# A change to a kernel

A Trainium2 kernel in raw Bass. Each change is traced through the code before it is run; then its result is given, and at the end why.

## The inputs

The reference program's inputs, by name, type and shape:

~~~text
x: float32 [4, 512, 512]
ctx_2048: float32 [4, 1024, 512]
mask_BxS2_bk0: bool [4, 1024]
g_xattn: float32 [2]
g_ffn: float32 [2]
L0_ffn_router_w: float32 [8, 512]
L0_ffn_wg: float32 [8, 512, 512]
L0_ffn_wu: float32 [8, 512, 512]
L0_ffn_wd: float32 [8, 512, 512]
L1_xattn_Wq: float32 [512, 512]
L1_xattn_bq: float32 [512]
L1_xattn_Wk: float32 [512, 512]
L1_xattn_bk: float32 [512]
L1_xattn_Wv: float32 [512, 512]
L1_xattn_bv: float32 [512]
L1_xattn_Wo: float32 [512, 512]
L1_xattn_bo: float32 [512]
L1_ffn_w1: float32 [8, 512, 2048]
L1_ffn_b1: float32 [8, 2048]
L1_ffn_w2: float32 [8, 2048, 512]
L1_ffn_b2: float32 [8, 512]
~~~

## The kernel

This version passes the check below. Parts that the changes do not touch are left out, as marked.

~~~python
from contextlib import ExitStack
import concourse.bass as bass
from concourse import mybir
F32 = mybir.dt.float32
BF16 = mybir.dt.bfloat16
ACT = mybir.ActivationFunctionType
ALU = mybir.AluOpType
AX_X = mybir.AxisListType.X
P = 128
B, S, D = 4, 512, 512
T = 1024
KC = D // P
NH, HD = 16, 32
VW = 3 * HD
# ... lines 15 to 22 left out
def context_phase(nc, sem, ctx, wk, bk, wv, keys_dram, values_dram, ident, ctxN, ctxT, x, xres, moments,
# ... lines 24 to 28 left out
    with ExitStack() as c:
        sb = lambda name, shape, dt: c.enter_context(nc.sbuf_tensor(name, shape, dt))
# ... lines 31 to 33 left out
        kst = sb("c_kst", [P, 2, 2, 512], BF16)
        vst = sb("c_vst", [P, 2, NH, VW], BF16)
# ... lines 36 to 47 left out
        ones_set = sem("c_ones_set")
# ... lines 49 to 57 left out
        with nc.Block() as block:
# ... lines 59 to 117 left out
            def _(act):
# ... lines 119 to 122 left out
                def copy(j):
                    for u in (0, 2):
                        act.wait_ge(xposed, j * QD + u + 1)
                        nc.scalar.copy(copy_view(j, u), psT[:, 0, :, :]).then_inc(even_copied, 1)
# ... lines 127 to 139 left out
                act.wait_ge(ones_set, 1)
# ... lines 141 to 159 left out
            def _(dve):
                def split(j, par):
                    for u in range(QD):
                        dve.wait_ge(hi_done, j * QD + u + 1)
                        hi, lo = split_views(j, par, u)
                        nc.vector.tensor_tensor(lo, rows32[:, par, u, :], hi, ALU.subtract).then_inc(lo_done, 1)
                def copy(j):
                    for u in (1, 3):
                        dve.wait_ge(xposed, j * QD + u + 1)
                        nc.vector.tensor_copy(copy_view(j, u), psT[:, 1, :, :]).then_inc(odd_copied, 1)
                def evacuate(q):
                    for k in range(QD):
                        dve.wait_ge(hi_out, q * 8 + k + 1)
                        nc.vector.scalar_tensor_tensor(kst[:, k % 2, 1, :], psG[:, k, :], bias[:, k:k + 1],
                                                       kst[:, k % 2, 0, :], ALU.add, ALU.subtract).then_inc(lo_out, 1)
                    for k in range(QD):
                        dve.wait_ge(hi_out, q * 8 + k + 5)
                        nc.vector.tensor_tensor(vst[:, k % 2, :, HD:2 * HD],
                                                psG[:, k, :].rearrange("p (h w) -> p h w", h=NH),
                                                vst[:, k % 2, :, 0:HD], ALU.subtract).then_inc(lo_out, 1)
                dve.sem_inc(odd_copied, 1)
                dve.sem_inc(lo_out, 4)
# ... lines 182 to 243 left out
def readout_phase(nc, sem, mask, gates, ident, ctxN, ctxT, xres, moments):
    SC = float(D) ** -0.5
    TC = T // P
    with ExitStack() as c:
        sb = lambda name, shape, dt: c.enter_context(nc.sbuf_tensor(name, shape, dt))
# ... lines 249 to 258 left out
        probs = sb("a_probs", [P, 2, T], F32)
        ppair = sb("a_ppair", [P, 2, 2, T], BF16)
        pT = sb("a_pT", [P, 2, 2 * TC, P], BF16)
        nmax = sb("a_nmax", [P, NT], F32)
# ... lines 263 to 277 left out
        scored = sem("a_scored")
        masked = sem("a_masked")
        maxed = sem("a_maxed")
        expd = sem("a_expd")
# ... lines 282 to 289 left out
        with nc.Block() as block:
# ... lines 291 to 301 left out
            def _(act):
# ... lines 303 to 306 left out
                def x_copy(t, par):
                    act.wait_ge(xposed, t + 3)
                    act.wait_ge(scored, t + 1)
                    nc.scalar.copy(xT[:, par, :, :], psX[:, :, :]).then_inc(xcopied, 1)
                def exponentials(t, par):
                    act.wait_ge(maxed, t + 1)
                    nc.scalar.activation(probs[:, par, :], probs[:, par, :], ACT.Exp,
                                         bias=nmax[:, bass.ds(t, 1)], accum_out=sums[:, bass.ds(t, 1)]).then_inc(expd, 1)
                    act.wait_ge(expd, t + 1)
                    act.wait_ge(pposed, t + 1)
                    nc.scalar.copy(ppair[:, par, 0, :], probs[:, par, :]).then_inc(phi_done, 1)
# ... lines 318 to 329 left out
                act.sem_inc(xcopied, 1)
                act.sem_inc(p_hi_copied, 1)
# ... lines 332 to 347 left out
            def _(dve):
                def normalise(t):
                    if not (isinstance(t, int) and t == 0):
                        dve.wait_ge(xlo_done, t)
                    nc.vector.tensor_scalar(xn[:, :], xres[:, bass.ds(t, 1), :].rearrange("p o d -> p (o d)"),
                                            moments[:, bass.ds(t, 1), 0], rstd[:, bass.ds(t, 1)],
                                            ALU.subtract, ALU.mult).then_inc(normed, 1)
                def x_lo(t, par):
                    dve.wait_ge(xhi_done, t + 1)
                    nc.vector.tensor_tensor(xpair[:, par, 1, :], xn[:, :], xpair[:, par, 0, :],
                                            ALU.subtract).then_inc(xlo_done, 1)
                def mask_and_max(t, par, b):
                    dve.wait_ge(scored, t + 3)
# ... lines 361 to 366 left out
                    nc.vector.tensor_reduce(nmax[:, bass.ds(t, 1)], probs[:, par, :], AX_X, ALU.max,
                                            negate=True).then_inc(maxed, 1)
                def p_lo(t, par):
                    dve.wait_ge(phi_done, t + 1)
                    nc.vector.tensor_tensor(ppair[:, par, 1, :], probs[:, par, :], ppair[:, par, 0, :],
                                            ALU.subtract).then_inc(plo_done, 1)
# ... lines 373 to 400 left out
                for s, n in ((xposed, 2), (scored, 2), (masked, 2), (pposed, 2), (p_lo_copied, 1), (readout, 2), (updated, 1)):
                    dve.sem_inc(s, n)
# ... lines 403 to 430 left out
            def _(pe):
# ... lines 432 to 438 left out
                def scores(t, par, b):
                    pe.wait_ge(xcopied, t + 2)
                    pe.wait_ge(masked, t + 1)
                    for h in range(2):
                        n = 0
                        for ra, rb in ((0, 0), (0, 1), (1, 0)):
                            for k in range(KC):
                                last = nc.tensor.matmul(psS[:, par, h * 512:(h + 1) * 512], xT[:, par, ra * KC + k, :],
                                                        ctxT[:, rb * KC + k, bass.ds(b * T + h * 512, 512)],
                                                        start=(n == 0), stop=(n == 3 * KC - 1))
                                n += 1
                    last.then_inc(scored, 1)
# ... lines 451 to 489 left out
def router_phase(nc, sem, router_w, weights, ident, xres, moments, wT, scales, expert_of, place, dispatch_dram):
    NS = NT + E - 1
    with ExitStack() as c:
        sb = lambda name, shape, dt: c.enter_context(nc.sbuf_tensor(name, shape, dt))
# ... lines 494 to 501 left out
        upper = sb("r_upper", [P, P], BF16)
# ... lines 503 to 553 left out
        above, slot, ended, mine = carve(0, E, NT), carve(1, NT, E), carve(2, NS, E), carve(3, NS, E)
        picked = w32[:, 1, 0, 0:NS * E].rearrange("p (n k) -> p n k", k=E)
        with nc.Block() as block:
# ... lines 557 to 605 left out
            def _(act):
# ... lines 607 to 644 left out
                for s, n in ((q_cast, 2), (xcopied, 1), (w_copied, 1)):
                    act.sem_inc(s, n)
# ... lines 647 to 657 left out
            def _(dve):
# ... lines 659 to 673 left out
                def normalise(t, j):
                    dve.wait_ge(x_lo, t + 1)
                    v.tensor_scalar(xn[:, j, :], xres[:, bass.ds(t, 1), :].rearrange("p o d -> p (o d)"),
                                    moments[:, bass.ds(t, 1), 0], rstd[:, bass.ds(t, 1)],
                                    ALU.subtract, ALU.mult).then_inc(normed, 1)
                def quantise(t, j):
# ... lines 680 to 691 left out
                    v.tensor_tensor(xpair[:, j, 1, :], xn[:, j, :], xpair[:, j, 0, :], ALU.subtract).then_inc(x_lo, 1)
# ... lines 693 to 702 left out
                for s, n in ((summed, 3), (mean_ready, 1), (cast, 3), (x_lo, 2), (w_xposed, 3), (xposed, 2), (judged, 2),
                             (logits_ready, 1)):
                    dve.sem_inc(s, n)
                dve.wait_ge(consts, CONSTS)
                dve.wait_ge(router_hi, 1)
                v.tensor_tensor(rpair[:, 1, :], rows[:, :], rpair[:, 0, :], ALU.subtract).then_inc(router_lo, 1)
# ... lines 709 to 728 left out
                upto = scan[0]
# ... lines 730 to 745 left out
                v.tensor_copy(place[:, :], placef[:, :]).then_inc(placed, 1)
# ... lines 747 to 762 left out
            def _(pe):
# ... lines 764 to 818 left out
                nc.tensor.matmul(psC[:, 0, 0:P], upper[:, :], cols, start=True, stop=True)
                nc.tensor.matmul(psC[:, 1, 0:P], onesb[:, :], cols, start=True, stop=True).then_inc(counted, 1)
def mixture_phase(nc, sem, ident, wT, scales, expert_of, dispatch_dram, mixture_dram):
    NS = NT + E - 1
    with ExitStack() as c:
        sb = lambda name, shape, dt: c.enter_context(nc.sbuf_tensor(name, shape, dt))
# ... lines 825 to 837 left out
        psG = c.enter_context(nc.psum_tensor("m_psG", [P, 2, 2, D], F32))
        psX = c.enter_context(nc.psum_tensor("m_psX", [P, 2 * KC, P], BF16))
        psH = c.enter_context(nc.psum_tensor("m_psH", [P, 2 * KC, P], BF16))
        psY = c.enter_context(nc.psum_tensor("m_psY", [P, 2, D], F32))
# ... lines 842 to 854 left out
        with nc.Block() as block:
            @block.sync
            def _(sp):
                def load(j, slot):
                    sp.wait_ge(xposed, j + 1)
                    sp.wait_ge(coef_ready, j + 1)
                    sp.dma_start(rows[:, slot, :].bitcast(F32), rows_v[bass.ds(j, 1)].rearrange("o p d -> p (o d)")).then_inc(loaded[slot], 16)
# ... lines 862 to 864 left out
                for i in range(2):
                    sp.sem_inc(stored[i], 16)
# ... lines 867 to 879 left out
            def _(act):
# ... lines 881 to 906 left out
                for s, n in ((xcopied, 1), (hcopied, 1)):
                    act.sem_inc(s, n)
# ... lines 909 to 920 left out
            def _(dve):
                v = nc.vector
                def coefficient(j, slot):
                    dve.wait_ge(loaded[slot], j // 4 * 16 + 16)
                    at = bass.ds(j, 1)
                    v.tensor_tensor(coef[:, at], rows[:, slot, D:D + 2].bitcast(F32), scales[:, 0, at], ALU.mult).then_inc(coef_ready, 1)
                def quantise(j, par):
# ... lines 928 to 930 left out
                    if not (isinstance(j, int) and j < 1):
# ... lines 932 to 950 left out
                def step(j, par, left, coef_too, slot):
                    if left >= 2:
                        quantise(j + 2, par)
                    if coef_too:
                        coefficient(j + 4, slot)
                    finish(j, par)
                for s, n in ((xposed, 4), (coef_ready, 4), (gated, 2), (prod_ready, 2), (hposed, 2), (lowered, 2), (scaled, 2), (q_cast, 2)):
                    dve.sem_inc(s, n)
# ... lines 959 to 968 left out
            def _(pe):
                def x_transposes(j, slot):
                    pe.wait_ge(loaded[slot], j // 4 * 16 + 16)
                    pe.wait_ge(xcopied, j + 1)
                    for k in range(KC):
                        last = nc.tensor.transpose(psX[:, k, :], rows[:, slot, k * P:(k + 1) * P], ident[:, :])
# ... lines 975 to 1016 left out
def gather_phase(nc, sem, place, gates, mixture_dram, xres, moments):
    with ExitStack() as c:
        sb = lambda name, shape, dt: c.enter_context(nc.sbuf_tensor(name, shape, dt))
# ... lines 1020 to 1023 left out
        with nc.Block() as block:
            @block.gpsimd
            def _(pool):
                for t in range(NT):
                    nc.gpsimd.indirect_dma_start(rows[:, t, :], None, mixture_dram[:, :],
                                                 bass.IndirectOffsetOnAxis(place[:, t:t + 1], 0)).then_inc(fetched[t], 16)
# ... lines 1030 to 1040 left out
HG = 4
KV_LOADS = 7
def load_keys_values(sp, b, g, keys_dram, values_dram, kst, vst, kv_loaded):
# ... lines 1044 to 1046 left out
    for i, r in enumerate((0, 0, 1)):
        for n in range(2):
            sp.dma_start(kst[i * HD:(i + 1) * HD, g, :, n * 512:(n + 1) * 512],
                         k_v[bb, g, n, r].rearrange("o d h t -> d (o h) t")).then_inc(kv_loaded[g], 16)
    sp.dma_start(vst[:, g, :, :, :].rearrange("p c h w -> p c (h w)"),
                 v_v[bb, g].rearrange("o p c n -> p (o c) n")).then_inc(kv_loaded[g], 16)
def query_phase(nc, wq, bq, wo, queries_dram, ident, xres, moments, woT, kst, ones_set, prefetch):
    queries_v = queries_dram.rearrange("b r (c p) s -> b c p r s", p=P)
    NTILE = 2 * QD + NT
    with ExitStack() as c:
        sb = lambda name, shape, dt: c.enter_context(nc.sbuf_tensor(name, shape, dt))
        sem = lambda name: c.enter_context(nc.semaphore(name))
# ... lines 1059 to 1066 left out
        xT = sb("q_xT", [P, 2, 2 * KC, S], BF16)
        qst = sb("q_qst", [P, 4, 2, S], BF16)
        psX = c.enter_context(nc.psum_tensor("q_psX", [P, 2, 2 * KC, P], BF16))
        psG = c.enter_context(nc.psum_tensor("q_psG", [P, 4, 512], F32))
# ... lines 1071 to 1087 left out
        with nc.Block() as block:
            @block.gpsimd
            def _(pool):
# ... lines 1091 to 1095 left out
                nc.gpsimd.memset(kst[3 * HD:, :, :, :], 1.0).then_inc(ones_set, 1)
            @block.sync
            def _(sp):
                for i, w in enumerate((wq, wo)):
# ... lines 1100 to 1103 left out
                for b in range(B):
                    for k in range(KC):
                        sp.wait_ge(lo_out, b * KC + k + 1)
                        sp.dma_start(queries_v[b, k], qst[:, k, :, :]).then_inc(stored[k], 16)
# ... lines 1108 to 1110 left out
            def _(act):
# ... lines 1112 to 1119 left out
                def copy(n):
                    act.wait_ge(xposed, n + 1)
                    if n >= 4 * QD:
                        act.wait_ge(gemm_done, ((n - 2 * QD) // QD - 1) * KC)
                    nc.scalar.copy(target(n), psX[:, 0, :, :]).then_inc(even_copied, 1)
                def evacuate(b):
                    for k in range(KC):
# ... lines 1127 to 1129 left out
                        nc.scalar.activation(qst[:, k, 0, :], psG[:, k, :], ACT.Identity,
# ... lines 1131 to 1141 left out
            def _(dve):
                def normalise(t):
                    if t >= 4:
                        dve.wait_ge(lo_done, t + 2 * QD - 3)
                    nc.vector.tensor_scalar(xn[:, t % 4, :], xres[:, t, :], moments[:, t, 0:1], rstd[:, t:t + 1],
                                            ALU.subtract, ALU.mult).then_inc(normed, 1)
                def split(n):
                    dve.wait_ge(hi_done, n + 1)
                    nc.vector.tensor_tensor(pair[:, n % 4, 1, :], source(n), pair[:, n % 4, 0, :],
                                            ALU.subtract).then_inc(lo_done, 1)
                def copy(n):
                    dve.wait_ge(xposed, n + 1)
                    if n >= 4 * QD:
                        dve.wait_ge(gemm_done, ((n - 2 * QD) // QD - 1) * KC)
                    nc.vector.tensor_copy(target(n), psX[:, 1, :, :]).then_inc(odd_copied, 1)
                def evacuate(b):
                    for k in range(KC):
                        dve.wait_ge(hi_out, b * KC + k + 1)
                        nc.vector.scalar_tensor_tensor(qst[:, k, 1, :], psG[:, k, :], bias[:, k:k + 1],
                                                       qst[:, k, 0, :], ALU.add, ALU.subtract).then_inc(lo_out, 1)
# ... lines 1162 to 1191 left out
                        if b > 0:
                            pe.wait_ge(lo_out, (b - 1) * KC + m + 1)
                        n = 0
                        for ra, rb in ((0, 0), (0, 1), (1, 0)):
                            for k in range(KC):
                                last = nc.tensor.matmul(psG[:, m, :], wqT[:, ra * KC + k, m * P:(m + 1) * P],
                                                        xT[:, b % 2, rb * KC + k, :], start=(n == 0), stop=(n == 3 * KC - 1))
                                n += 1
                        last.then_inc(gemm_done, 1)
                for n in range(NTILE):
                    transposes(n)
                    if n >= 4 * QD - 1 and n % QD == 3:
                        gemm((n - 4 * QD + 1) // QD)
                gemm(B - 1)
def attention_phase(nc, queries_dram, keys_dram, values_dram, mixed_dram, ident, kst, vst, kv_loaded, ones_set):
    SC = float(HD) ** -0.5
    KR, AR = 3 * HD, 3 * HD + 3
# ... lines 1209 to 1217 stand in the diff
    with ExitStack() as c:
# ... lines 1219 to 1236 stand in the diff
        max_scored, maxed = sem("t_max_scored"), sem("t_maxed")
# ... lines 1238 to 1271 stand in the diff
                def load(b, g):
                    bb = bass.ds(b, 1)
                    def put(dst, src):
                        sp.dma_start(dst, src).then_inc(loaded[g], 16)
                    for i, r in enumerate((0, 1, 0)):
                        put(qst[i * HD:(i + 1) * HD, g, :, :], q_v[bb, g, r].rearrange("o d h s -> d (o h) s"))
                    if not (isinstance(b, int) and b == 0):
                        load_keys_values(sp, b, g, keys_dram, values_dram, kst, vst, kv_loaded)
                def put_max(b, g):
                    sp.wait_ge(n_copied, b * G + g + 1)
                    sp.dma_start(qst[KR:AR, g, :, :].rearrange("r h (u s) -> r (h u) s", u=4),
                                 nrows[:, :]).then_inc(max_loaded[g], 16)
                def batch(b):
                    for h in range(NH):
                        if (h + 1) % G == 2:
                            b2, h2, _ = ahead(b, h + 1, 0, 4 * (MAXAHEAD - 1))
                            if within(b2, h2):
                                put_max(b2, h2 // G)
                        sp.wait_ge(copied_out, b * NH + h + 3)
# ... lines 1291 to 1297 stand in the diff
                for g in range(G):
                    load(0, g)
                put_max(0, 0)
                with sp.Fori(0, LAST) as b:
                    batch(b)
                batch(LAST)
                for i in range(2):
                    sp.wait_ge(stored[i], 16 * (B * NH // 2 + 1))
            @block.gpsimd
            def _(pool):
# ... lines 1308 to 1319 stand in the diff
                    for _, h, u in steps(b):
# ... lines 1321 to 1326 stand in the diff
            @block.scalar
# ... lines 1328 to 1353 stand in the diff
                        if u == 3:
                            copy_out(b, h)
                with act.Fori(0, LAST) as b:
                    batch(b)
# ... lines 1358 to 1418 stand in the diff
                    batch(b)
# ... lines 1420 to 1493 stand in the diff
def output_phase(nc, mixed_dram, rsum_dram, bv, bo, ident, xres, woT, x3_dram, gates, xeT, prefetch):
    PER = S // E
    parts_v = mixed_dram.rearrange("b r (c p) s -> b r p c s", p=P)
    sums_v = mixed_dram.rearrange("b r (h d) s -> b r h d s", d=HD)
    rsum_v = rsum_dram.rearrange("b (c g) s -> b g c s", g=P // HD)
    xe_v = xeT[:, :, :, :].rearrange("p r (f e) (b s) -> p f b r e s", e=P // PER, b=B)
    with ExitStack() as c:
        sb = lambda name, shape, dt: c.enter_context(nc.sbuf_tensor(name, shape, dt))
        sem = lambda name: c.enter_context(nc.semaphore(name))
        parts = sb("o_parts", [P, 2, 3, KC, S], F32)
        sums = sb("o_sums", [B * NH, S], F32)
        bias = sb("o_bias", [P, KC], F32)
        bob = sb("o_bob", [P, D], F32)
        cpair = sb("o_cpair", [P, 2, 2, KC, S], BF16)
        half = sb("o_half", [P, NT], F32)
        stats = sb("o_stats", [P, NT, 6], F32)
# ... lines 1510 to 1514 left out
        psG = c.enter_context(nc.psum_tensor("o_psG", [P, 4, D], F32))
        psX = c.enter_context(nc.psum_tensor("o_psX", [P, 2, 2 * KC, P], BF16))
# ... lines 1517 to 1529 left out
        with nc.Block() as block:
            @block.sync
            def _(sp):
# ... lines 1533 to 1537 left out
                def load_rsums(b):
                    for g in range(P // HD):
                        sp.dma_start(parts[g * HD:(g + 1) * HD, b % 2, 2, :, :],
                                     rsum_v[b:b + 1, g].to_broadcast([HD, KC, S])).then_inc(rsum_loaded[b % 2], 16)
                for b in range(B):
                    sp.dma_start(sums[b * NH:(b + 1) * NH, :], sums_v[b, 2, :, 0, :]).then_inc(sums_loaded, 16)
# ... lines 1544 to 1553 left out
                for b in range(B):
# ... lines 1555 to 1560 left out
                    sp.dma_start(x3_dram[b * S:(b + 1) * S, :].rearrange("(u p) d -> p u d", p=P),
# ... lines 1562 to 1609 left out
            def _(dve):
                def divide(b):
# ... lines 1612 to 1620 left out
                    for k in range(KC):
                        dve.wait_ge(c_hi, b * KC + k + 1)
                        nc.vector.scalar_tensor_tensor(cpair[:, b % 2, 1, k, :], parts[:, b % 2, 0, k, :], bias[:, k:k + 1],
                                                       cpair[:, b % 2, 0, k, :], ALU.add, ALU.subtract).then_inc(c_lo, 1)
# ... lines 1625 to 1638 left out
                def normalise(b):
                    dve.wait_ge(rstd_ready, b + 1)
                    for t in range(b * QD, (b + 1) * QD):
                        if t >= 4:
                            dve.wait_ge(lo_done, t - 3)
                        nc.vector.tensor_scalar(xn[:, t % 4, :], xres[:, t, :], mom[:, t, 0:1], rstd[:, t:t + 1],
                                                ALU.subtract, ALU.mult).then_inc(normed, 1)
                def x_low(b):
                    for t in range(b * QD, (b + 1) * QD):
                        dve.wait_ge(hi_done, t + 1)
                        nc.vector.tensor_tensor(xpair[:, t % 4, 1, :], xn[:, t % 4, :], xpair[:, t % 4, 0, :],
                                                ALU.subtract).then_inc(lo_done, 1)
# ... lines 1651 to 1697 left out
def expert_phase(nc, w1, b1, w2, b2, ident, x3_dram, gates, xeT, piece, w1_loaded, xres, out):
    F = w1.shape[2]
    FC = F // P
    G = FC // 2
    W = 4
    FB = F // W
    PER = S // E
# ... lines 1705 to 1709 left out
    with ExitStack() as c:
        sb = lambda name, shape, dt: c.enter_context(nc.sbuf_tensor(name, shape, dt))
        sem = lambda name: c.enter_context(nc.semaphore(name))
# ... lines 1713 to 1723 left out
        psG = c.enter_context(nc.psum_tensor("e_psG", [P, 4, 2, NTOK], F32))
        psO = c.enter_context(nc.psum_tensor("e_psO", [P, 2, D], F32))
        psB = c.enter_context(nc.psum_tensor("e_psB", [P, P], F32))
# ... lines 1727 to 1744 left out
        with nc.Block() as block:
            @block.sync
            def _(sp):
# ... lines 1748 to 1750 left out
                def load2(e, p):
                    if not (isinstance(e, int) and e == 0):
                        sp.wait_ge(w2_lo, (e - 1) * W + p + 1)
                    sp.dma_start(raw2(p), w2_v[bass.ds(e, 1), p].rearrange("o p c d -> p (o c) d")).then_inc(w2_loaded[p], 16)
                def load_x(e):
# ... lines 1756 to 1759 left out
                    sp.dma_start(b2b[:, :], b2[ee, :].to_broadcast([P, D])).then_inc(x_loaded, 16)
# ... lines 1761 to 1776 left out
                sp.sem_inc(stored, 32)
# ... lines 1778 to 1793 left out
            def _(act):
# ... lines 1795 to 1822 left out
                act.sem_inc(lifted, G)
# ... lines 1824 to 1834 left out
            def _(dve):
                def low1(e, p):
                    dve.wait_ge(w1_hi, e * W + p + 1)
                    nc.vector.tensor_tensor(half1(1, p), raw1(p), half1(0, p), ALU.subtract).then_inc(w1_lo, 1)
                def low2(e, p):
                    dve.wait_ge(w2_hi, e * W + p + 1)
                    nc.vector.tensor_tensor(half2(1, p), raw2(p), half2(0, p), ALU.subtract).then_inc(w2_lo, 1)
                def h_low(e, g):
                    dve.wait_ge(h_hi, e * G + g + 1)
                    nc.vector.tensor_tensor(hT[:, 1, 2 * g:2 * g + 2, :], g32[:, g % 2, :, :], hT[:, 0, 2 * g:2 * g + 2, :],
                                            ALU.subtract).then_inc(h_lo, 1)
# ... lines 1846 to 1851 left out
                def update(e):
                    dve.wait_ge(stored, e * 32 + 32)
                    dve.wait_ge(lowered, e * W + 2 * W)
                    for m in range(2):
                        dve.wait_ge(based, e * 2 + m + 3)
                        nc.vector.scalar_tensor_tensor(outs[:, m, :], psO[:, m, :], gates[:, 3:4], base[:, m, :],
# ... lines 1858 to 1874 left out
                for s, n in ((h_lo, 4), (based, 2), (updated, 2)):
                    dve.sem_inc(s, n)
# ... lines 1877 to 1883 left out
            def _(pe):
# ... lines 1885 to 1899 left out
                def lower(e, k):
# ... lines 1901 to 1906 left out
                    for m in range(2):
                        for i, (ra, rb) in enumerate(((0, 0), (0, 1), (1, 0))):
# ... lines 1909 to 1917 left out
                pe.sem_inc(lowered, W)
# ... lines 1919 to 1924 left out
def flamingo_kernel(nc, a, out):
# ... lines 1926 to 1935 left out
    def sem(name):
        used.append(nc.alloc_semaphore(name))
        return used[-1]
    with ExitStack() as c:
# ... lines 1940 to 1950 left out
        with ExitStack() as moe:
# ... lines 1952 to 1954 left out
            place = moe.enter_context(nc.sbuf_tensor("place", [P, NT], mybir.dt.int32))
# ... lines 1956 to 1958 left out
            gather_phase(nc, sem, place, gates, mixture_dram, xres, moments)
        nc.clear_and_free_semaphores(used)
        nc.all_engine_barrier()
        with ExitStack() as late:
            woT = late.enter_context(nc.sbuf_tensor("woT", [P, 2 * KC, D], BF16))
            with ExitStack() as slots:
                kst = slots.enter_context(nc.sbuf_tensor("kst", [3 * HD + 3, HG, HG, T], BF16))
                vst = slots.enter_context(nc.sbuf_tensor("vst", [P, HG, T // P, HG, VW], BF16))
                ones_set = slots.enter_context(nc.semaphore("ones_set"))
# ... lines 1968 to 2005 left out
~~~

## The check

Each version is built for the chip and then run in the instruction-level simulator with its race detector on. The run must end, and the outputs must be finite and agree with the reference within bounds. A version can fail by a data race, a semaphore race, a deadlock, NaN or inf, wrong values, a read of memory that it has not written, or a refusal by the build. The simulator fills memory that was never written with NaN and refuses most reads of bytes that still belong to an earlier tile.

## Change 1, to the kernel above

~~~diff
--- before.py
+++ after.py
@@ -1209,9 +1209,8 @@
     G = HG
     TC = T // P
     AHEAD, MAXAHEAD = 4, 6
-    ER, PR = 4, 8
-    HI_ON_DVE = (0, 2)
-    LO_ON_POOL = (0, 2, 3)
+    RING = 8
+    LO_ON_POOL = (0, 2)
     NLD = 3
     q_v = queries_dram.rearrange("b r (g h d) s -> b g r d h s", g=G, h=G)
     mixed_v = mixed_dram.rearrange("b r (h d) s -> b h r d s", h=NH)
@@ -1219,18 +1218,16 @@
         sb = lambda name, shape, dt: c.enter_context(nc.sbuf_tensor(name, shape, dt))
         sem = lambda name: c.enter_context(nc.semaphore(name))
         qst = sb("t_qst", [AR, G, G, S], BF16)
-        e32 = sb("t_e32", [P, ER, 2, S], F32)
-        probs = sb("t_probs", [P, PR, 2, 2, S], BF16)
+        e32 = sb("t_e32", [P, RING, 2, S], F32)
+        low = sb("t_low", [P, RING, 2, S], BF16)
         nmax = sb("t_nmax", [P, 2, G, 4], F32)
         nrest = sb("t_nrest", [P, G, 4], F32)
         nparts = sb("t_nparts", [P, P // (4 * G), G, 4], BF16)
         nrows = sb("t_nrows", [3 * 4 * G, P], BF16)
         ost = sb("t_ost", [VW, 2, S], F32)
-        psM = c.enter_context(nc.psum_tensor("t_psM", [P, 2, 512], F32))
-        psE = c.enter_context(nc.psum_tensor("t_psE", [P, 2, 2, S], F32))
+        psM = c.enter_context(nc.psum_tensor("t_psM", [P, 2, 2, 512], F32))
+        psE = c.enter_context(nc.psum_tensor("t_psE", [P, 2, S], F32))
         psO = c.enter_context(nc.psum_tensor("t_psO", [P, 2, S], F32))
-        psN = psM[:, 0, 0:P // 2].bitcast(BF16)
-        EARLY_BANKS = (psM[:, :, :], psE[:, 0, :, :], psE[:, 1, :, :])
         loaded = [sem(f"t_loaded{i}") for i in range(G)]
         max_loaded = [sem(f"t_max_loaded{i}") for i in range(G)]
         zeros_set = sem("t_zeros_set")
@@ -1238,34 +1235,56 @@
         n1_done, nrest_done, n2_done, n3_done = (sem("t_n1_done"), sem("t_nrest_done"), sem("t_n2_done"), sem("t_n3_done"))
         n_xposed, n_copied = sem("t_n_xposed"), sem("t_n_copied")
         scored, expd = sem("t_scored"), sem("t_expd")
-        hi_act, hi_dve = sem("t_hi_act"), sem("t_hi_dve")
         lo_dve, lo_pool = sem("t_lo_dve"), sem("t_lo_pool")
         mixed = sem("t_mixed")
         copied_out = sem("t_copied_out")
         stored = [sem(f"t_stored{i}") for i in range(2)]
         def upto(quarters, head, u):
             return head * len(quarters) + sum(q <= u for q in quarters)
-        HI_ON_ACT = tuple(u for u in range(4) if u not in HI_ON_DVE)
         LO_ON_DVE = tuple(u for u in range(4) if u not in LO_ON_POOL)
-        def wait_hi(eng, head, u):
-            dve = u in HI_ON_DVE
-            eng.wait_ge(hi_dve if dve else hi_act, upto(HI_ON_DVE if dve else HI_ON_ACT, head, u))
         def wait_lo(eng, head, u):
             pool = u in LO_ON_POOL
             eng.wait_ge(lo_pool if pool else lo_dve, upto(LO_ON_POOL if pool else LO_ON_DVE, head, u))
         def slot(h, u):
-            return (h * 4 + u) % PR
+            return (h * 4 + u) % RING
+        def upper(h, u):
+            return e32[:, slot(h, u), :, :].rearrange("p i s -> p (i s)").bitcast(BF16).rearrange(
+                "p (i s w) -> p i s w", i=2, w=2)[:, :, :, 1]
         def ahead(b, h, u, n):
             h, u = h + (u + n) // 4, (u + n) % 4
             return b + h // NH, h % NH, u
         def steps(b):
             return [(b, h, u) for h in range(NH) for u in range(4)]
         LAST = B - 1
-        EARLY = [(0, h, u) for h in range(MAXAHEAD) for u in range(4)]
+        EARLY = 4 * MAXAHEAD
+        GROUP = 4 * G
         def within(b, h):
             return not (isinstance(b, int) and b > LAST)
-        def max_group_ends(h, u):
-            return h % G == G - 1 and u == 3
+        def place_of_max(b, m):
+            after = (m - 2) // GROUP
+            return m + (max(0, after) if isinstance(b, int) and b == 0 else after)
+        def place_of_rows(k):
+            return (GROUP + 1) * k + GROUP + 2
+        def banks_of(place):
+            return psM[:, place % 2, :, :]
+        def rows_of(g):
+            return banks_of(place_of_rows(g))[:, 0, 0:P // 2].bitcast(BF16)
+        def wait_free(pe, b, place):
+            if isinstance(b, int) and b == 0 and place < 2:
+                return
+            k, other = divmod(place - 2 - GROUP - 2, GROUP + 1)
+            if other == 0 and not (isinstance(b, int) and b == 0 and k < 0):
+                pe.wait_ge(n_copied, b * G + k + 1)
+            else:
+                m = next(m for m in range(-2, place + 1) if place_of_max(b, m) == place - 2)
+                seen = b * 4 * NH + m + 1
+                pe.wait_ge(maxed, min(seen, B * 4 * NH) if isinstance(b, int) else seen)
+        def rows_due(b, h, u):
+            if h % G == 2 and u == 2:
+                b2, h2, _ = ahead(b, h, 0, 4 * (MAXAHEAD - 1))
+                if within(b2, h2):
+                    return b2, h2 // G
+            return None
         with nc.Block() as block:
             @block.sync
             def _(sp):
@@ -1291,7 +1310,7 @@
                         sp.dma_start(mixed_v[bass.ds(b, 1), h].rearrange("o r d s -> (o r) d s"),
                                      ost[:, h % 2, :]).then_inc(stored[h % 2], 16)
                         if h % G == G - 1 and not (isinstance(b, int) and b == LAST):
-                            sp.wait_ge(mixed, (b * NH + h) * 4 + 4 + PR)
+                            sp.wait_ge(mixed, (b * NH + h) * 4 + 4 + RING)
                             load(b + 1, h // G)
                 for i in range(2):
                     sp.sem_inc(stored[i], 16)
@@ -1308,12 +1327,29 @@
                 def halves(b, h, u):
                     head = b * NH + h
                     if u in LO_ON_POOL:
-                        wait_hi(pool, head, u)
-                        pool.wait_ge(expd, head * 4 + u + 1)
-                        nc.gpsimd.tensor_tensor(probs[:, slot(h, u), 1, :, :], e32[:, (h * 4 + u) % ER, :, :], probs[:, slot(h, u), 0, :, :],
+                        before = upto(LO_ON_DVE, head, u)
+                        if not (isinstance(before, int) and before == 0):
+                            pool.wait_ge(lo_dve, before)
+                        pool.wait_ge(expd, head * 8 + 2 * u + 2)
+                        nc.gpsimd.tensor_tensor(low[:, slot(h, u), :, :], e32[:, slot(h, u), :, :], upper(h, u),
                                                 ALU.subtract).then_inc(lo_pool, 1)
+                def max_parts(b, g):
+                    k = b * G + g
+                    pool.wait_ge(maxed, k * GROUP + GROUP)
+                    if not (isinstance(b, int) and b == 0 and g == 0):
+                        pool.wait_ge(n_xposed, k)
+                    m, zeros = nmax[:, g % 2, :, :], nparts[:, 3, :, :]
+                    nc.gpsimd.tensor_tensor(nparts[:, 0, :, :], m, zeros, ALU.subtract).then_inc(n1_done, 1)
+                    pool.wait_ge(n1_done, k + 1)
+                    nc.gpsimd.tensor_tensor(nrest[:, :, :], m, nparts[:, 0, :, :], ALU.subtract).then_inc(nrest_done, 1)
+                    pool.wait_ge(nrest_done, k + 1)
+                    nc.gpsimd.tensor_tensor(nparts[:, 1, :, :], nrest[:, :, :], zeros, ALU.subtract).then_inc(n2_done, 1)
+                    pool.wait_ge(n2_done, k + 1)
+                    nc.gpsimd.tensor_tensor(nparts[:, 2, :, :], nrest[:, :, :], nparts[:, 1, :, :],
+                                            ALU.subtract).then_inc(n3_done, 1)
                 nc.gpsimd.memset(nparts[:, :, :, :], 0.0).then_inc(zeros_set, 1)
                 pool.wait_ge(zeros_set, 1)
+                max_parts(0, 0)
                 for n in range(AHEAD):
                     halves(*ahead(0, 0, 0, n))
                 def batch(b):
@@ -1321,6 +1357,8 @@
                         b2, h2, u2 = ahead(b, h, u, AHEAD)
                         if within(b2, h2):
                             halves(b2, h2, u2)
+                        if u == 0 and (due := rows_due(b, h, 2)):
+                            max_parts(*due)
                 with pool.Fori(0, LAST) as b:
                     batch(b)
                 batch(LAST)
@@ -1328,26 +1366,31 @@
             def _(act):
                 def exponentials(b, h, u):
                     head = b * NH + h
-                    act.wait_ge(scored, head * 4 + u + 1)
-                    if not (isinstance(b, int) and b == 0 and h * 4 + u < ER):
-                        wait_lo(act, head + (u - ER) // 4, (u - ER) % 4)
-                    if u in HI_ON_DVE:
-                        nc.scalar.activation(e32[:, (h * 4 + u) % ER, :, :], psE[:, u % 2, :, :], ACT.Exp, scale=SC).then_inc(expd, 1)
-                    else:
-                        act.wait_ge(mixed, head * 4 + u + 1)
-                        nc.scalar.activation(probs[:, slot(h, u), 0, :, :], psE[:, u % 2, :, :], ACT.Exp, scale=SC).then_inc(hi_act, 1)
-                        nc.scalar.activation(e32[:, (h * 4 + u) % ER, :, :], psE[:, u % 2, :, :], ACT.Exp, scale=SC).then_inc(expd, 1)
+                    act.wait_ge(mixed, head * 4 + u + 1)
+                    for i in range(2):
+                        act.wait_ge(scored, head * 8 + 2 * u + i + 1)
+                        nc.scalar.activation(e32[:, slot(h, u), i, :], psE[:, i, :], ACT.Exp, scale=SC).then_inc(expd, 1)
+                def max_copy(b, g):
+                    k = b * G + g
+                    act.wait_ge(n_xposed, k + 1)
+                    if not (isinstance(b, int) and b == 0 and g == 0):
+                        pb, pg = (b, g - 1) if g else (b - 1, G - 1)
+                        act.wait_ge(max_loaded[pg], pb * 16 + 16)
+                    nc.scalar.copy(nrows[:, :], rows_of(g)[0:3 * G * 4, :]).then_inc(n_copied, 1)
                 def copy_out(b, h):
                     head = b * NH + h
-                    act.wait_ge(mixed, head * 4 + 4 + PR)
+                    act.wait_ge(mixed, head * 4 + 4 + RING)
                     act.wait_ge(stored[h % 2], b * 16 * (NH // 2) + h // 2 * 16 + 16)
                     nc.scalar.copy(ost[:, h % 2, :], psO[0:VW, h % 2, :]).then_inc(copied_out, 1)
                 act.sem_inc(copied_out, 2)
-                act.sem_inc(mixed, PR)
+                act.sem_inc(mixed, RING)
+                max_copy(0, 0)
                 for n in range(AHEAD):
                     exponentials(*ahead(0, 0, 0, n))
                 def batch(b):
                     for _, h, u in steps(b):
+                        if due := rows_due(b, h, u):
+                            max_copy(*due)
                         b2, h2, u2 = ahead(b, h, u, AHEAD)
                         if within(b2, h2):
                             exponentials(b2, h2, u2)
@@ -1358,61 +1401,28 @@
                 batch(LAST)
             @block.vector
             def _(dve):
-                def maximum(b, h, u, banks=EARLY_BANKS[0]):
-                    n = (b * NH + h) * 4 + u
-                    dve.wait_ge(max_scored, n + 1)
-                    nc.vector.tensor_reduce(nmax[:, h // G % 2, h % G, u:u + 1], banks.rearrange("p a t -> p (a t)"),
+                def maximum(b, h, u):
+                    m = 4 * h + u
+                    dve.wait_ge(max_scored, b * 4 * NH + m + 1)
+                    nc.vector.tensor_reduce(nmax[:, h // G % 2, h % G, u:u + 1],
+                                            banks_of(place_of_max(b, m)).rearrange("p a t -> p (a t)"),
                                             AX_X, ALU.max, negate=True).then_inc(maxed, 1)
-                def max_parts(b, g):
-                    k = b * G + g
-                    dve.wait_ge(maxed, k * 16 + 16)
-                    m = nmax[:, g % 2, :, :]
-                    if not (isinstance(b, int) and b == 0 and g == 0):
-                        dve.wait_ge(n_xposed, k)
-                    nc.vector.tensor_copy(nparts[:, 0, :, :], m).then_inc(n1_done, 1)
-                    dve.wait_ge(n1_done, k + 1)
-                    nc.vector.tensor_tensor(nrest[:, :, :], m, nparts[:, 0, :, :], ALU.subtract).then_inc(nrest_done, 1)
-                    dve.wait_ge(nrest_done, k + 1)
-                    nc.vector.tensor_copy(nparts[:, 1, :, :], nrest[:, :, :]).then_inc(n2_done, 1)
-                    dve.wait_ge(n2_done, k + 1)
-                    nc.vector.tensor_tensor(nparts[:, 2, :, :], nrest[:, :, :], nparts[:, 1, :, :],
-                                            ALU.subtract).then_inc(n3_done, 1)
-                def max_copy(b, g):
-                    k = b * G + g
-                    dve.wait_ge(n_xposed, k + 1)
-                    if not (isinstance(b, int) and b == 0 and g == 0):
-                        pb, pg = (b, g - 1) if g else (b - 1, G - 1)
-                        dve.wait_ge(max_loaded[pg], pb * 16 + 16)
-                    nc.vector.tensor_copy(nrows[:, :], psN[0:3 * G * 4, :]).then_inc(n_copied, 1)
-                def low(b, h, u):
+                def halves(b, h, u):
                     head = b * NH + h
-                    if u in HI_ON_DVE:
-                        dve.wait_ge(expd, head * 4 + u + 1)
-                        dve.wait_ge(mixed, head * 4 + u + 1)
-                        nc.vector.tensor_copy(probs[:, slot(h, u), 0, :, :], e32[:, (h * 4 + u) % ER, :, :]).then_inc(hi_dve, 1)
                     if u in LO_ON_DVE:
-                        wait_hi(dve, head, u)
-                        dve.wait_ge(expd, head * 4 + u + 1)
-                        nc.vector.tensor_tensor(probs[:, slot(h, u), 1, :, :], e32[:, (h * 4 + u) % ER, :, :], probs[:, slot(h, u), 0, :, :],
+                        dve.wait_ge(expd, head * 8 + 2 * u + 2)
+                        nc.vector.tensor_tensor(low[:, slot(h, u), :, :], e32[:, slot(h, u), :, :], upper(h, u),
                                                 ALU.subtract).then_inc(lo_dve, 1)
-                dve.wait_ge(zeros_set, 1)
-                for b, h, u in EARLY:
-                    maximum(b, h, u, EARLY_BANKS[(4 * h + u) % 3])
-                    if max_group_ends(h, u):
-                        max_parts(b, h // G)
-                        max_copy(b, h // G)
+                for m in range(EARLY):
+                    maximum(*ahead(0, 0, 0, m))
                 for n in range(AHEAD - 1):
-                    low(*ahead(0, 0, 0, n))
+                    halves(*ahead(0, 0, 0, n))
                 def batch(b):
                     for _, h, u in steps(b):
                         b2, h2, u2 = ahead(b, h, u, AHEAD - 1)
                         if within(b2, h2):
-                            low(b2, h2, u2)
-                        if h % G == 2 and u in (0, 2):
-                            b3, h3, _ = ahead(b, h, 0, 4 * (MAXAHEAD - 1))
-                            if within(b3, h3):
-                                (max_parts if u == 0 else max_copy)(b3, h3 // G)
-                        b2, h2, u2 = ahead(b, h, u, 4 * MAXAHEAD)
+                            halves(b2, h2, u2)
+                        b2, h2, u2 = ahead(b, h, u, EARLY)
                         if within(b2, h2):
                             maximum(b2, h2, u2)
                 with dve.Fori(0, LAST) as b:
@@ -1420,74 +1430,65 @@
                 batch(LAST)
             @block.tensor
             def _(pe):
-                def max_scores(b, h, u, banks=EARLY_BANKS[0], seen=None):
-                    n = (b * NH + h) * 4 + u
+                def max_scores(b, h, u):
+                    m = 4 * h + u
                     g = h // G
                     if h % G == 0 and u == 0:
                         pe.wait_ge(loaded[g], b * 16 * NLD + 16 * NLD)
                         pe.wait_ge(kv_loaded[g], b * 16 * KV_LOADS + 16 * KV_LOADS)
-                    seen = n if seen is None else seen
-                    if not (isinstance(seen, int) and seen <= 0):
-                        pe.wait_ge(maxed, seen)
+                    wait_free(pe, b, place_of_max(b, m))
                     for i in range(2):
-                        last = nc.tensor.matmul(banks[:, i, :], qst[0:KR, g, h % G, u * P:(u + 1) * P],
+                        last = nc.tensor.matmul(banks_of(place_of_max(b, m))[:, i, :], qst[0:KR, g, h % G, u * P:(u + 1) * P],
                                                 kst[0:KR, g, h % G, i * 512:(i + 1) * 512], start=True, stop=True)
                     last.then_inc(max_scored, 1)
-                def max_transpose(b, g, seen):
-                    k = b * G + g
-                    pe.wait_ge(n3_done, k + 1)
-                    pe.wait_ge(maxed, seen)
-                    nc.tensor.transpose(psN, nparts[:, :, :, :].rearrange("p r h u -> p (r h u)"),
+                def max_transpose(b, g):
+                    pe.wait_ge(n3_done, b * G + g + 1)
+                    wait_free(pe, b, place_of_rows(g))
+                    nc.tensor.transpose(rows_of(g), nparts[:, :, :, :].rearrange("p r h u -> p (r h u)"),
                                         ident[:, :]).then_inc(n_xposed, 1)
-                def scores(b, h, u):
-                    s = (b * NH + h) * 4 + u
+                def scores(b, h, u, i):
+                    s = (b * NH + h) * 8 + 2 * u + i
                     g = h // G
-                    if h % G == 0 and u == 0:
+                    if h % G == 0 and u == 0 and i == 0:
                         pe.wait_ge(max_loaded[g], b * 16 + 16)
-                    if not (isinstance(b, int) and b == 0 and h == 0 and u < 2):
+                    if not (isinstance(b, int) and b == 0 and h == 0 and u == 0):
                         pe.wait_ge(expd, s - 1)
-                    for i in range(2):
-                        k = 2 * u + i
-                        last = nc.tensor.matmul(psE[:, u % 2, i, :], kst[:, g, h % G, k * P:(k + 1) * P],
-                                                qst[:, g, h % G, :], start=True, stop=True)
-                    last.then_inc(scored, 1)
-                def mix(b, h, u):
+                    k = 2 * u + i
+                    nc.tensor.matmul(psE[:, i, :], kst[:, g, h % G, k * P:(k + 1) * P],
+                                     qst[:, g, h % G, :], start=True, stop=True).then_inc(scored, 1)
+                def mix(b, h, u, i):
                     head = b * NH + h
                     g = h // G
-                    wait_lo(pe, head, u)
-                    if u == 0:
-                        pe.wait_ge(copied_out, head + 1)
+                    if i == 0:
+                        wait_lo(pe, head, u)
+                        if u == 0:
+                            pe.wait_ge(copied_out, head + 1)
+                    for r, part in enumerate((upper(h, u), low[:, slot(h, u), :, :])):
+                        last = nc.tensor.matmul(psO[0:VW, h % 2, :], vst[:, g, 2 * u + i, h % G, :],
+                                                part[:, i, :], start=(u == 0 and i == 0 and r == 0),
+                                                stop=(u == 3 and i == 1 and r == 1))
+                    if i == 1:
+                        last.then_inc(mixed, 1)
+                pe.wait_ge(ones_set, 1)
+                for m in range(EARLY):
+                    if m == GROUP + 2:
+                        max_transpose(0, 0)
+                    max_scores(*ahead(0, 0, 0, m))
+                for n in range(AHEAD):
                     for i in range(2):
-                        for r in range(2):
-                            last = nc.tensor.matmul(psO[0:VW, h % 2, :], vst[:, g, 2 * u + i, h % G, :],
-                                                    probs[:, slot(h, u), r, i, :], start=(u == 0 and i == 0 and r == 0),
-                                                    stop=(u == 3 and i == 1 and r == 1))
-                    last.then_inc(mixed, 1)
-                pe.wait_ge(ones_set, 1)
-                for b, h, u in EARLY:
-                    max_scores(b, h, u, EARLY_BANKS[(4 * h + u) % 3], 4 * h + u - 2)
-                    if max_group_ends(h, u):
-                        max_transpose(b, h // G, h * 4 + u + 1)
-                        pe.wait_ge(n_copied, b * G + h // G + 1)
-                pe.wait_ge(maxed, len(EARLY))
-                for n in range(AHEAD):
-                    scores(*ahead(0, 0, 0, n))
+                        scores(*ahead(0, 0, 0, n), i)
                 def batch(b):
                     for _, h, u in steps(b):
-                        if h % G == 2 and u == 2:
-                            b3, h3, _ = ahead(b, h, 0, 4 * (MAXAHEAD - 1))
-                            if within(b3, h3):
-                                seen = (b * NH + h + MAXAHEAD) * 4 + u
-                                max_transpose(b3, h3 // G, min(seen, B * NH * 4) if isinstance(b, int) else seen)
-                        b2, h2, u2 = ahead(b, h, u, AHEAD)
-                        if within(b2, h2):
-                            scores(b2, h2, u2)
-                        mix(b, h, u)
-                        if h % G == 2 and u == 2 and within(b3, h3):
-                            pe.wait_ge(n_copied, b3 * G + h3 // G + 1)
-                        b2, h2, u2 = ahead(b, h, u, 4 * MAXAHEAD)
+                        if due := rows_due(b, h, u):
+                            max_transpose(*due)
+                        b2, h2, u2 = ahead(b, h, u, EARLY)
                         if within(b2, h2):
                             max_scores(b2, h2, u2)
+                        b2, h2, u2 = ahead(b, h, u, AHEAD)
+                        for i in range(2):
+                            if within(b2, h2):
+                                scores(b2, h2, u2, i)
+                            mix(b, h, u, i)
                 with pe.Fori(0, LAST) as b:
                     batch(b)
                 batch(LAST)
~~~

### Trace

1. Hunks in order.
 - Constants: `ER, PR` become `RING = 8`; `LO_ON_POOL = (0, 2)`.
 - Buffers: `e32` grows to [P,8,2,S] F32, `probs` becomes `low` [P,8,2,S] BF16, `psM` becomes 4 banks and `psE` 2 banks.
 - Helpers: `upper`, `place_of_max`, `place_of_rows`, `banks_of`, `rows_of`, `wait_free`, `rows_due`. `hi_act`, `hi_dve` are removed.
 - sync: `PR` becomes `RING`.
 - Pool: `halves` waits change; `max_parts` moves in from Vector.
 - Scalar: exponentials per bank; `max_copy` moves in.
 - Vector: `maximum` on rotating banks, `halves` for u = 1, 3.
 - Tensor: `scores`, `mix` per half; maxima through `wait_free`.

2. Space. Per partition `e32` goes from 4·2·512·4 = 16384 to 32768 bytes; `probs` was 8·2·2·512·2 = 32768, `low` is 16384. The sum is unchanged. PSUM: 4 + 2 + 2 = 8 banks, as before (2 + 4 + 2).

3. Is `upper` right? The e32 slot, flattened to [P,1024] F32 and bitcast, gives 2048 bf16; index w = 1 is the high half of each little-endian word, so the value is e truncated to bf16. `low` = e − trunc(e), exact in fp32, then rounded to bf16. The pair carries about 16 bits. Moving operand `part[:, i, :]` is [P,512] bf16 with step 2, starting 2 bytes past a word. The Trainium skill requires only element-size alignment for SBUF operands, so this is legal. Whether the slice then `bitcast` builds is the builder's matter; the slot's range is contiguous in each partition, and the kernel already bitcasts a sliced row, `rows[:, slot, :].bitcast(F32)`.

4. With looped b, `slot(h,u)` and h are Python integers, since `steps` uses range(NH). `ahead` gives b + h//NH; 64 steps per batch is a multiple of 8, so slots agree across batches.

5. Places, batch 0. `after=(m-2)//16`; for m 0..17 it is ≤ 0 (m=17: 15//16=0), so places 0..17. `place_of_rows(0)` = 18. m=18: after 1, place 19. m=33 → 34; rows(1) = 35; m=34: after 2, 36. m=49: 51, rows(2)=52; m=50: 53; m=63: 61//16=3, place 66. rows(3) = 17·3+18 = 69.
 Batch 1: m=0: after −1, place −1; m=1: 0; rows(−1) = 1; m=2: 2. Batch 0 spans 68 places counting from rows(−1)=1 in relative terms, so batch 1 relative −1 is absolute 67, 0 is 68, rows(3)=69 is relative 1, m=2 is 70. With 68 even, the parity of `place % 2` is consistent. Python's −1 % 2 = 1 = 67 % 2, which agrees.

6. `wait_free` for a place needs the user of place−2 drained. Condition: place−2 = 17k+18 gives rows k. Batch 0, place 20 (m=19): place−20 = 0, k=0, other 0, wait `n_copied` ≥ 1. Place 18 (rows 0): divmod(−2,17) = (−1,15); m with place 16 is 16; waits maxed ≥ 17. Place 19 (m=18): prior 17, m=17, maxed ≥ 18. Place 21: prior 19, m=18, maxed ≥ 19. Place 3 in batch 0: divmod(−17,17) = (−1,0), k<0 on integer b=0, so it falls to the else branch: prior place 1, m=1, maxed 2. In the search m starts at −2: batch 0 `place_of_max(0,-2)` = −2, harmless.
 For b symbolic, place −1 (m=0): prior −3. divmod(−21,17) = (−2,13). m=−2: after −4//16=−1, place −3. Found; seen = b·64 − 1, the previous batch's m=62 (place 65 = relative −3). Correct. Place 3 (m=3): k=−1, other 0: `n_copied` ≥ 4b, rows 3 of the previous batch. Correct. Place 1, as rows(3) of batch b−1, is computed with which b?

7. `rows_due(b,h,u)`: at h%4==2 and u==2, target head h+5. For h=2: h2=7, group 1; h=6: 11, group 2; h=10: 15, group 3; h=14: 19 → b+1, h 3, group 0. So group 0 of batch b+1 has `place_of_rows(0)` = 18 with b+1, and group 3 of batch b is place 69 with b. In `wait_free(b, 69)`: 69−20 = 49, divmod(49,17) = (2,15); prior place 67: m=64: after 62//16=3, place 67. The range reaches m=69. seen = 64b+65, capped for integer b at 256. For b=0 `place_of_max(0,64)` = 67 also. For the last batch, group 3: m=64 never exists, prior real user of that parity is place 65 (m=62), min(257,256)=256 covers it.

8. Order on Tensor at the step. `max_transpose` comes before `max_scores(ahead 24)`. At h=2,u=2 the step is 10, and max_scores is m=34, place 36. Already issued: m ≤ 33, place 34. rows(1) is place 35. Consistent. At h=14,u=2: step 58, next max is 82 = batch+1 m=18, place 19 after rows 18. Group 3: h=10,u=2 is step 42, next m=66 = batch+1 m=2, place 2 after rows at 1. Good. Early: rows 0 before m=18.

9. Does Vector agree on banks? `maximum(b,m)` uses `banks_of(place_of_max(b,m))`; in the Fori body at h ≥ 10 it passes b+1 symbolic, or with the trailing integer b. For the peeled early m ≥ 0 with b=0, integer; inside Fori b symbolic. Batch 0's heads 6..15 are reached in Fori iteration 0 with b symbolic: `place_of_max` for m ≥ 24 has after ≥ 1, so the max(0,·) does not matter. Good. `wait_free` there with symbolic b=0, m=24, place 25: prior 23, fine. Does a symbolic wait ever name a negative value? b+1 places only; fine.

10. `max_parts` on Pool writes bf16 from `nmax` F32 minus bf16 zeros `nparts[:,3]`; zeros were set and waited. It reads no PSUM. `max_parts(k)` waits maxed ≥ 16k+16, and `n_xposed` ≥ k protects nparts. nrest rewritten: previous reader, part 2 of k−1, is covered by n3_done, which the Tensor waited before n_xposed. Who protects `nmax` parity g%2? Group k+2's maxima overwrite group k's. Group k+2's first maximum is m=16(k+2); it needs max_scores, which in Tensor order follows the rows(k) transpose (before m=16k+18) that waited `n3_done` ≥ k+1. Closed by that chain.

11. Pool order. `max_parts` for group at step h%4==2,u==0, after halves step+4. Group 1 at step 8: needs maxed ≥ 32; Tensor at step 7 has issued m ≤ 31. Tensor step 7 occurs before step 10's transpose, and requires halves of earlier steps only. Vector's maximum 31 is at its step 7 after halves(10): needs expd of 10, which needs Tensor scores(10), issued at Tensor step 6. No cycle there. Pool's preceding halves at step 8 is quarter 12: u=0, waits `lo_dve` ≥ 6 (quarters up to 11) and expd of 12, i.e. 26. Scores(12) is issued at Tensor step 8, before step 10. Fine. Vector halves(11) is at its step 8. Exponentials(12) on Scalar at its step 8 precedes max_copy at step 10. Good.

12. Startup. Scalar: `max_copy(0,0)` first, awaiting transposition; Tensor issues it at m=18, needing Pool n3, needing maxed 16. Vector performs maxima 0..23. m=19 waits n_copied 1. Scalar provides it. Pool's `max_parts(0,0)` precedes halves. sync `put_max(0,0)` waits n_copied 1. Then scores wait max_loaded[0]. Closed.

13. `put_max` in sync for batch happens at (h+1)%4==2, h=1, with ahead(h+1=2) head 7: waits n_copied 2, then `copied_out` ≥ h+3. n_copied 2 arises at Tensor step 10 (h=2,u=2). Sync at h=1 blocks before store of head 1. `copied_out(2)`'s store wait: copy_out(h) waits `stored[h%2]` ≥ h//2·16+16. Scalar's copy_out(1) needs one prior increment from sync. copy_out for h=3 needs 32: store of head 1. At Scalar step 10, copied heads ≤ 1; head 1 needs stored[1] ≥ 16, pre-incremented. No block.

14. Ring hazards. exponentials(n) writes slot n%8: waits `mixed` ≥ n+1 with `sem_inc(mixed,8)`, so mix n−8 is complete. mix n−8 waited `wait_lo` for low, so the low reader of e32 is done too. `low` slot rewrite: halves(n) waits expd(n), which followed mixed n−8. For u on Pool the extra `lo_dve` wait is ordering only. lo count: `upto(LO_ON_POOL, head, u)` equals Pool halves so far, single incrementer. mix reads `upper`, ordered by low's wait on expd. `mixed` has Scalar's initial sem_inc and Tensor increments, as before; waits start at ≥ n+1, and Scalar's own wait follows its sem_inc. sync waits `head*4+4+8`, reachable only after all.
 Could Tensor's increments and Scalar's 8 commute into an early wait? Scalar's sem_inc precedes max_copy, and Tensor's mix needs expd, after it.

15. `scores` s: waits expd ≥ s−1, so exponential s−2 on the same bank is done. s=1, u=0 skip; s=2 waits 1. Right. Deadlock in Tensor order: scores(n+4,0) waits expd 2(n+4)−1, exponential of quarter n+3 half 0, needing mixed ≥ n+4, i.e. mix n−5. Fine.
 psO: mix(h, u=0, i=0) waits `copied_out` ≥ head+1 with sem_inc 2, so head−2 copied. Same.

16. Bank sharing: rows_of(g) uses bank 0 of its pair, read by Scalar, while Vector reads the other pair. Previous use drained. Transpose writes bank bytes 0..255 bf16 [P,128]; bf16 identity, as before. place parity: rows(0) place 18 → pair 0; Scalar's group uses `rows_of(g)` alike. m=18 (place 19) uses pair 1. m=19 (place 20) waits n_copied. psE halves are separate banks; Scalar reads bank i while Tensor writes bank 1−i. No conflict.

17. nrows: max_copy(k) waits `max_loaded[pg]` of previous put_max: pb·16+16. Group g increments once per batch. Right. For (b+1, 0): pb=b, pg=3. Is there a stall? Scalar at step 10 waits on put_max(0,0), long since done; at step 58 waits put_max(b,3), issued by sync at h=9 after n_copied. Then `load(b+1,·)` rewrites qst rows 0..96 and kst of group g after mixed at h=3; max rows 96..98 of qst written by put_max(b+1,0) at sync h=13, after h=3's mixed wait. Is `kst`'s group free? Max scores of batch b+1 group 0 start at step 40, needing that load: sync at h=3 waits copied_out 6 (head 3). Fine at step 15. Group 3's load sits at sync h=15, Tensor needs it at b+1 m=48: step 24 of b+1. Sync at h=13 waits n_copied for step 58, then proceeds. Scores of quarter n+4 of group 0 in b+1 need put_max at step 60, copied at step 58. Good.

18. Truncated upper: accuracy about 2^-16 relative, similar to rounding pairs. `wait_free` with `maxed` waits is single-incrementer. Vector formerly waited `zeros_set`; it no longer touches nparts, and Tensor reads `nparts[:,3]` after n3_done, issued by Pool past its zeros wait.

19. Weighing: the riskiest new access is the reuse of a psM pair around the transposed rows; `pe.wait_ge(n_copied, b * G + k + 1)` closes it, and the 68-place parity holds across batches. The interleaved bf16 view is the remaining builder risk. The forecast is a pass.

Verdict before the run: it passes the check (chance of passing: 80 in 100).

### Result

The version passed the check. It also gave the right result on a Trainium2 chip.

## Why change 1 passed

A near version deadlocked:

~~~text
DeadlockException: Deadlock detected!
simulate(): machine quiescent with 41 timeline(s) still parked — deadlock:
  core 0 I-10033: parked on SemWait { wait: SyncWait { sync_type: semaphore, id: 140, ant_name: Some("t_expd"), wait_mode: sem_ge_imm, wait_value: Some(480), wait_reg: None }, receive_overhead_ns: 7 }
  core 0 I-12033: parked on SemWait { wait: SyncWait { sync_type: semaphore, id: 132, ant_name: Some("t_maxed"), wait_mode: sem_ge_imm, wait_value: Some(257), wait_reg: None }, receive_overhead_ns: 29 }
[cut]
~~~

From that version to this one:

~~~diff
--- before.py
+++ after.py
@@ -1278,5 +1278,6 @@
             else:
                 m = next(m for m in range(-2, place + 1) if place_of_max(b, m) == place - 2)
-                pe.wait_ge(maxed, b * 4 * NH + m + 1)
+                seen = b * 4 * NH + m + 1
+                pe.wait_ge(maxed, min(seen, B * 4 * NH) if isinstance(b, int) else seen)
         def rows_due(b, h, u):
             if h % G == 2 and u == 2:
@@ -1338,10 +1339,10 @@
                     if not (isinstance(b, int) and b == 0 and g == 0):
                         pool.wait_ge(n_xposed, k)
-                    m = nmax[:, g % 2, :, :]
-                    nc.gpsimd.tensor_copy(nparts[:, 0, :, :], m).then_inc(n1_done, 1)
+                    m, zeros = nmax[:, g % 2, :, :], nparts[:, 3, :, :]
+                    nc.gpsimd.tensor_tensor(nparts[:, 0, :, :], m, zeros, ALU.subtract).then_inc(n1_done, 1)
                     pool.wait_ge(n1_done, k + 1)
                     nc.gpsimd.tensor_tensor(nrest[:, :, :], m, nparts[:, 0, :, :], ALU.subtract).then_inc(nrest_done, 1)
                     pool.wait_ge(nrest_done, k + 1)
-                    nc.gpsimd.tensor_copy(nparts[:, 1, :, :], nrest[:, :, :]).then_inc(n2_done, 1)
+                    nc.gpsimd.tensor_tensor(nparts[:, 1, :, :], nrest[:, :, :], zeros, ALU.subtract).then_inc(n2_done, 1)
                     pool.wait_ge(n2_done, k + 1)
                     nc.gpsimd.tensor_tensor(nparts[:, 2, :, :], nrest[:, :, :], nparts[:, 1, :, :],
~~~

The easiest break is the reuse of a `psM` pair by the last transpose of maxima. For group 3 of the last batch, `place_of_rows(3)` is 69, so `wait_free` looks for the user of place 67. `place_of_max` gives place 67 to m = 64, the first maximum of a next batch. With b = 3, `seen = b * 4 * NH + m + 1` is 192 + 65 = 257. Only B·4·NH = 4·64 = 256 maxima exist, so nothing can raise `maxed` to 257.

The near version waited for exactly that value: its message shows `t_maxed` parked at 257, likely the Tensor queue. That queue stops at step 42 (h = 10, u = 2), before the scores of quarter 46. The parked `t_expd` wait of 480 fits Vector's `halves` for quarter 47: 59·8 + 6 + 2 = 480, with 476 reachable.

The line `pe.wait_ge(maxed, min(seen, B * 4 * NH) if isinstance(b, int) else seen)` caps the wait at 256. That is enough, because the last real user of the pair is m = 62 at place 65. It is also reachable: m = 63 is issued at step 39. In the looped batches the next batch exists, so 64b + 65 is met. The rule that a wait must not exceed the increments comes from the code; the message confirms it.

The trace in hindsight. Step 7 decided it: it computed place 69, the absent m = 64 and the cap `min(257,256)=256`, and named m = 62 as the real earlier user.

False: step 11, "after halves(10): needs expd of 10". Quarter 10 has u = 2, and `LO_ON_DVE` is (1, 3), so Vector does nothing for it; its previous half is quarter 9. False: step 17, "rewrites qst rows 0..96"; `load` writes rows 0 to 95, and row 96 belongs to `put_max`.

Step 16's "bf16 identity" rests on left-out lines. The pass settles the doubt of step 3, that the interleaved bf16 view builds; the chip run with right results covers that view as well.

To carry over. When a wait count is computed from the position of a buffer's previous user, run it for the last trip, where that user may belong to a batch that does not exist, and compare it with the total number of increments.
